# A change to a kernel

A Trainium2 kernel in raw Bass. Each change is traced through the code before it is run; then its result is given, and at the end why.

## The inputs

From the reference program:

~~~python
kernel_name = 'mk_xattn_ffn_d1_seqx_r4_6fd75a'
~~~

The reference program's inputs, by name, type and shape:

~~~text
x: float32 [1, 2048, 256]
ctx_1024: float32 [1, 1601, 256]
mask_BxS2_bk0: bool [1, 1601]
L0_xattn_ln_x_g: float32 [256]
L0_xattn_ln_x_b: float32 [256]
L0_xattn_ln_l_g: float32 [256]
L0_xattn_ln_l_b: float32 [256]
L0_xattn_q_gamma: float32 [64]
L0_xattn_k_gamma: float32 [64]
L0_xattn_W_q: float32 [256, 256]
L0_xattn_W_kv: float32 [256, 512]
L0_xattn_W_out: float32 [256, 256]
L0_xattn_b_out: float32 [256]
L0_ffn_w1: float32 [1024, 256]
L0_ffn_conv_w: float32 [1024, 1, 3]
L0_ffn_conv_b: float32 [1024]
L0_ffn_w2: float32 [256, 1024]
~~~

## The kernel

This version passes the check below. Parts that the changes do not touch are left out, as marked.

~~~python
from contextlib import ExitStack
import numpy as np
import concourse.bass as bass
from concourse import mybir
ALU = mybir.AluOpType
ACT = mybir.ActivationFunctionType
AX = mybir.AxisListType
F32 = mybir.dt.float32
F16 = mybir.dt.float16
BF16 = mybir.dt.bfloat16
I32 = mybir.dt.int32
U8 = mybir.dt.uint8
P = 128
ROUND = 12582912.0
HALF_AT = 1536.0
# ... lines 16 to 18 left out
QUANT_EPS = 1e-5
# ... lines 20 to 23 left out
class Chain:
    def __init__(self, engine, sem, before=0, passed=None):
        self.engine, self.sem, self.before, self.n, self.passed = engine, sem, before, 0, passed
    def __call__(self, instruction):
        self.n += 1
        instruction.then_inc(self.sem, 1)
        self.engine.wait_ge(self.sem, self.before + self.n)
        if self.passed is not None:
            self.engine.sem_inc(self.passed, 1)
# ... lines 33 to 37 left out
):
    S, D = x.shape[1], x.shape[2]
# ... lines 40 to 43 left out
    HID = w1.shape[0]
    T = S // P
# ... lines 46 to 51 left out
    NT = 2 * (XP + CP)
    QUAD = 4
    HP = H // 2
    OW = DH + 1
    CHUNK = 4 * P
    NCH = S // CHUNK
    SUB = CHUNK // P
    VW = 2 * DH + 1
    BT = 2
    BC = BT * P
    NB = T // BT
    FB = 4 * P
    NF = S // FB
    FT = FB // P
# ... lines 66 to 70 left out
    with es:
        def sb(name, shape, dt):
            return es.enter_context(nc.sbuf_tensor(name, shape, dt))
        def sem(name):
            return es.enter_context(nc.semaphore(name))
# ... lines 76 to 80 left out
        xs = sb("xs", [P, NT, D], F32)
# ... lines 82 to 98 left out
        ones = sb("ones", [P, P], F32)
# ... lines 100 to 118 left out
        fst = sb("fst", [P, 4, 6], F32)
        fmv = sb("fmv", [P, 4, 2], F32)
        frs = sb("frs", [P, 2, 4], F32)
        fq = sb("fq", [P, 3, 4], F32)
        fu = sb("fu", [P, 4, FT], F32)
        edges = sb("edges", [P, J, 2], F32)
        shifts = sb("shifts", [P, 3], F32)
        arena = sb("arena", [P, 11268], F32)
        at = [0]
        def view(words):
            at[0] += words
            assert at[0] <= arena.shape[1]
            return arena[:, at[0] - words:at[0]]
# ... lines 132 to 150 left out
        y_late = [y, probf[:, 0:2 * D].rearrange("p (t d) -> p t d", t=2)]
# ... lines 152 to 166 left out
        uq = [qf[:, 2 * HID + n * HID // 2:2 * HID + (n + 1) * HID // 2].bitcast(F16) for n in range(2)]
        ores = [cbuf[:, (2 + n) * BT * D:(3 + n) * BT * D].rearrange("p (t d) -> p t d", t=BT) for n in range(2)]
        probh = arena[:, 0:QUAD * 2 * CHUNK].bitcast(BF16).rearrange("p (k e c two) -> p k e c two", k=QUAD, e=2, two=2)[:, :, :, :, 1]
        names = """w_norm w_rest w_proj mask_in w_ffn pairs_in ident_ready consts zero_ready count_step
            count_ready scale_ready limit_ready max_ps max_step max_taken qst_ready kq_ready shift_col shift_ps
            shift_ready kb_ready col_in stats_step rstd_step rstd_ready z_ready zt_ready
            lnt_ready kc_ready v_ps proj_ready raw_ready vhi_ready vlo_ready sq_ready ss_ready rms_ready qkn_ready
            qkt_ready kh_ready kl_ready qh_ready ql_ready wabs_ready wsum_ps wmean_step
# ... lines 175 to 181 stand in the diff
        scores_ready = [sem(f"scores_ready{j}") for j in range(QUAD)]
        exp_done = [sem(f"exp_done{j}") for j in range(QUAD)]
        rest_ready = [sem(f"rest_ready{j}") for j in range(QUAD)]
# ... lines 185 to 190 stand in the diff
        block = es.enter_context(nc.Block())
        pq = bank[0].rearrange("p (t g c) -> p t g c", t=2, g=HP)
        zt = bank[1].rearrange("p (k t c) -> p k t c", k=KD, t=2)
# ... lines 194 to 199 left out
        uqt = [t[:, 0:512].bitcast(F16) for t in ut]
# ... lines 201 to 204 left out
        def product_bank(n, t):
            return ob[t % 2 if n == NF - 1 else 0]
        row_banks = [(bx[:, :], by[:, :]), (bank[0], bank[1]), (bank[4], bank[5])]
# ... lines 208 to 217 stand in the diff
        def quads_of(engine):
            engine.wait_ge(s["count_ready"], 1)
            return engine.value_load(counti[64:65, 0:1], min_val=1, max_val=CP // 2) + XP // 2
# ... lines 221 to 247 left out
        def _(sp):
            sp.dma_start(xs[:, 0:2, :], xt[:, 0:2, :]).then_inc(d_x[0], 16)
            sp.dma_start(wqkv[:, :, 0:INNER], w_q.rearrange("(k p) n -> p k n", p=P)).then_inc(s["w_proj"], 16)
            sp.dma_start(wqkv[:, :, INNER:3 * INNER], w_kv.rearrange("(k p) n -> p k n", p=P)).then_inc(s["w_proj"], 16)
            for n in range(1, XP):
                sp.dma_start(xs[:, 2 * n:2 * n + 2, :], xt[:, 2 * n:2 * n + 2, :]).then_inc(d_x[n], 16)
# ... lines 254 to 261 left out
            sp.dma_start(xs[0:CREST, T + 2 * CFULL, :], crow[0:CREST, :]).then_inc(d_c[CFULL], 16)
# ... lines 263 to 270 left out
            for d in d_x + d_c:
                sp.wait_ge(d, 16)
                sp.sem_inc(s["pairs_in"], 1)
            nq = quads_of(sp)
            def stage_keys(g, n, i, first=False):
                for pr in range(2):
                    if not first:
                        wait(sp, scores_ready[2 * pr + 1], n)
                        sp.sem_inc(s["passed"], 1)
                    sp.dma_start(kst[:, pr, :, :, :], kk[:, g, bass.ds(i * QUAD + 2 * pr, 2), :, :]).then_inc(k_staged[pr], 16)
            def stage_queries(c, g):
                cols = bass.ds(c * CHUNK, CHUNK)
                sp.dma_start(qs[:, g, 0, :], qh[:, g, cols]).then_inc(q_staged[g], 16)
                sp.dma_start(qs[:, g, 1, :], ql[:, g, cols]).then_inc(q_staged[g], 16)
# ... lines 285 to 292 left out
            sp.sem_inc(s["passed"], 1)
# ... lines 294 to 298 left out
            sp.sem_inc(s["passed"], 1)
# ... lines 300 to 319 left out
            for n in range(NB - 1):
                sp.wait_ge(s["res_ready"], n * BT + BT)
                sp.dma_start(outt[:, n * BT:(n + 1) * BT, :], ores[n % 2]).then_inc(stored[n % 2], 16)
            for t in range(BT):
                sp.wait_ge(s["res_ready"], (NB - 1) * BT + t + 1)
                sp.dma_start(outt[:, (NB - 1) * BT + t:(NB - 1) * BT + t + 1, :], ores[1][:, t:t + 1, :]).then_inc(stored[1], 16)
            sp.wait_ge(stored[0], 16 * (NB // 2))
            sp.wait_ge(stored[1], 16 * (NB // 2 - 1 + BT))
        @block.gpsimd
        def _(pool):
# ... lines 330 to 332 left out
            g.affine_select(out=ident[:], in_=ident[:], compare_op=ALU.not_equal, fill=1.0, base=0,
# ... lines 334 to 336 left out
            g.memset(halves[:], -0.5).then_inc(s["consts"], 1)
            g.memset(ones[:], 1.0).then_inc(s["consts"], 1)
            g.memset(one16[:], 1.0).then_inc(s["consts"], 1)
            g.memset(shifts[:, 0:1], ROUND_HALF).then_inc(s["consts"], 1)
            g.memset(shifts[:, 1:2], -HALF_AT).then_inc(s["consts"], 1)
            g.memset(shifts[:, 2:3], ROUND).then_inc(s["consts"], 1)
            pool.wait_ge(s["consts"], 6)
            def norm_scale(n, kind):
                wait(pool, "stats_step", 4 * n + 4)
                wait(pool, "z_ready", n)
                pool.sem_inc(s["passed"], 1)
                if kind == "latent":
                    g.tensor_scalar(rs[:, 0, :], mv[:, :, 1], 1.0 + LN_EPS, LN_EPS * LN_EPS, ALU.mult, ALU.add).then_inc(s["rstd_step"], 1)
                else:
                    g.tensor_scalar(rs[:, 0, :], mv[:, :, 1], LN_EPS, None, ALU.add).then_inc(s["rstd_step"], 1)
                pool.wait_ge(s["rstd_step"], n + 1)
                pool.sem_inc(s["passed"], 1)
                g.tensor_tensor(rs[:, 1, :], rs[:, 0, :], halves[:, 0:2], ALU.pow).then_inc(s["rstd_ready"], 1)
            def heads_scale(n, g0):
# ... lines 356 to 358 left out
                g.tensor_tensor(f[2], f[0], halves[:, :].rearrange("p (t g) -> p t g", t=2)[:, :, g0:], ALU.pow).then_inc(s["rms_ready"], 1)
# ... lines 360 to 369 left out
            def prep_scale(b, cols=slice(0, 2)):
                pool.wait_ge(s["prep_step"], 4 * b + 4)
                pool.sem_inc(s["passed"], 1)
# ... lines 373 to 381 stand in the diff
                pool.wait_ge(s["w_rest"], 64)
                step = Chain(pool, s["bias_step"], 0)
                step(g.tensor_copy(bparts[:, 0, :], bout[:, 0, :]))
                step(g.tensor_tensor(bout[:, 1, :], bout[:, 0, :], bparts[:, 0, :], ALU.subtract))
                step(g.tensor_copy(bparts[:, 1, :], bout[:, 1, :]))
                step(g.tensor_tensor(bout[:, 0, :], bout[:, 1, :], bparts[:, 1, :], ALU.subtract))
                step(g.tensor_copy(bparts[:, 2, :], bout[:, 0, :]))
                for i in range(3):
                    last = g.tensor_scalar(bparts[:, i, :], bparts[:, i, :], ident[0:3, i:i + 1], None, ALU.mult)
                step(last)
                step(g.tensor_tensor(bparts[:, 0, :], bparts[:, 0, :], bparts[:, 1, :], ALU.add))
                step(g.tensor_tensor(bparts[:, 3, :], bparts[:, 0, :], bparts[:, 2, :], ALU.add))
# ... lines 394 to 408 left out
        def _(dve):
# ... lines 410 to 426 left out
            def key_bias():
                dve.wait_ge(s["col_in"], 16 * (CFULL + 1))
                e.tensor_scalar(kb[:, T:NT], mcol[:, :], -MASKED, MASKED + SHIFT, ALU.mult, ALU.add).then_inc(s["kb_ready"], 1)
            def gamma_product():
# ... lines 431 to 436 left out
                e.tensor_scalar(counti[64:65, 1:2], grow[64:65, DH:DH + 1], float(DH) ** 0.5, SAFE,
                                ALU.mult, ALU.is_gt).then_inc(s["limit_ready"], 1)
# ... lines 439 to 441 left out
            def stats(n):
# ... lines 443 to 448 left out
                dve.sem_inc(s["passed"], 1)
                for t in range(2):
                    e.bn_stats(st[:, t, :], token_tile(n, t)).then_inc(s["stats_step"], 1)
                for t in range(2):
                    dve.wait_ge(s["stats_step"], n * 4 + 2)
                    dve.sem_inc(s["passed"], 1)
# ... lines 455 to 462 left out
            def squares(n, g0):
# ... lines 464 to 466 left out
                e.tensor_scalar(ss[:, 0, :].rearrange("p (t g) -> p t g", t=2)[:, :, g0:],
                                ss[:, 1, :].rearrange("p (t g) -> p t g", t=2)[:, :, g0:],
                                1.0 / DH, RMS_EPS * RMS_EPS, ALU.mult, ALU.max).then_inc(s["ss_ready"], 1)
            def v_low(n):
                wait(dve, "vhi_ready", n + 1)
                slots = bass.ds(2 * n, 2)
                e.tensor_tensor(v[:, slots, :, DH + 1:VW], pv, v[:, slots, :, 0:DH], ALU.subtract).then_inc(s["vlo_ready"], 1)
# ... lines 474 to 481 left out
            def k_low(n):
                wait(dve, "kh_ready", n + 1)
                slots = kk[:, :, bass.ds(2 * n, 2), :, :]
                e.tensor_tensor(slots[:, :, :, 1, :], pk.rearrange("p t g c -> p g t c"), slots[:, :, :, 0, :], ALU.subtract).then_inc(s["kl_ready"], 1)
            def q_low(n):
                wait(dve, "qh_ready", n + 1)
                cols = bass.ds(n * 2 * P, 2 * P)
# ... lines 489 to 522 left out
                dve.sem_inc(s["passed"], 1)
# ... lines 524 to 532 left out
            with dve.If(unsafe(dve) > 0):
# ... lines 534 to 540 left out
                for hp in range(HP):
                    with dve.Fori(0, T) as t:
                        cols = bass.ds(t * P, P)
# ... lines 544 to 551 left out
                                dve.sem_inc(s["passed"], 1)
# ... lines 553 to 577 left out
            def weights_summed(n):
                dve.wait_ge(s["w_ffn"], 32)
                half = (w1raw, w2raw)[n // 2][:, n % 2 * (HID * D // P // 2):(n % 2 + 1) * (HID * D // P // 2)]
                e.tensor_reduce(wsum[:, n:n + 1], half, AX.X, ALU.add, apply_absolute_value=True).then_inc(s["wabs_ready"], 1)
# ... lines 582 to 585 left out
            def weights_mean():
# ... lines 587 to 590 left out
                e.reciprocal(wmean[:, 2:4], wmean[:, 0:2]).then_inc(s["wmean_ready"], 2)
# ... lines 592 to 597 left out
            def sums_inverted(v):
                dve.wait_ge(s["out_ready"], v + 1)
                e.reciprocal(rec[:, :, :], wide[:, :, :, DH]).then_inc(s["rec_step"], 1)
            def heads_weighed(v, c, hp):
                dst = att[:, bass.ds(c * SUB, SUB), hp * 2 * DH:(hp + 1) * 2 * DH].rearrange("p s (e d) -> p e s d", e=2)
                dve.wait_ge(s["rec_step"], v + 1)
                dve.sem_inc(s["passed"], 1)
                for eh in range(2):
                    last = e.tensor_tensor(dst[:, eh, :, :], wide[:, eh, :, 0:DH],
                                           rec[:, eh, :].rearrange("p (s a) -> p s a", a=1).to_broadcast([P, SUB, DH]), ALU.mult)
                last.then_inc(s["heads_done"], 1)
# ... lines 609 to 616 left out
            def tile_of(b, t):
                return xs[:, bass.ds(b * 2 + t, 1), :].rearrange("p a d -> p (a d)")
            def add_attention(b):
                dve.wait_ge(s["y_ps"], b + 1)
                e.tensor_tensor(pair_of_tiles(b), rows_bank(b)[1].rearrange("p (t d) -> p t d", t=2), pair_of_tiles(b), ALU.add).then_inc(s["x1_ready"], 1)
            def row_stats(b, c0=0):
                dve.wait_ge(s["x1_ready"], b + 1)
                dve.sem_inc(s["passed"], 1)
                for t in range(2):
                    e.bn_stats(fst[:, c0 + t, :], tile_of(b, t)).then_inc(s["prep_step"], 1)
            def row_moments(b, c0=0):
                dve.wait_ge(s["prep_step"], 4 * b + 2)
                dve.sem_inc(s["passed"], 1)
                for t in range(2):
                    e.bn_aggr(fmv[:, c0 + t, :], fst[:, c0 + t, :]).then_inc(s["prep_step"], 1)
            def row_normed(b):
                dve.wait_ge(s["rstd2_ready"], b + 1)
                dve.sem_inc(s["passed"], 1)
                for t in range(2):
                    last = e.tensor_scalar(y[:, t, :], tile_of(b, t), fmv[:, t, 0:1], frs[:, 1, t:t + 1], ALU.subtract, ALU.mult)
                last.then_inc(s["row_step"], 1)
            def row_largest(b):
                dve.wait_ge(s["row_step"], 7 * b + 1)
                e.tensor_reduce(fq[:, 0, 0:2], y, AX.X, ALU.max, apply_absolute_value=True).then_inc(s["row_step"], 1)
            def row_scale(b):
                dve.wait_ge(s["row_step"], 7 * b + 2)
                e.tensor_scalar(fq[:, 1, 0:2], fq[:, 0, 0:2], QUANT_EPS, 1.0 / 127.0, ALU.max, ALU.mult).then_inc(s["row_step"], 1)
            def row_inverse(b):
                dve.wait_ge(s["row_step"], 7 * b + 3)
                e.reciprocal(fq[:, 2, 0:2], fq[:, 1, 0:2]).then_inc(s["row_step"], 1)
            def row_rounded(b):
                dve.wait_ge(s["row_step"], 7 * b + 4)
                dve.sem_inc(s["passed"], 1)
                for t in range(2):
                    last = e.tensor_scalar(y[:, t, :], y[:, t, :], fq[:, 2, t:t + 1], ROUND, ALU.mult, ALU.add)
                last.then_inc(s["row_step"], 1)
            def row_scaled_back(b):
                dve.wait_ge(s["row_step"], 7 * b + 5)
                dve.sem_inc(s["passed"], 1)
                for t in range(2):
                    last = e.tensor_scalar(y[:, t, :], y[:, t, :], ROUND, fq[:, 1, t:t + 1], ALU.subtract, ALU.mult)
                last.then_inc(s["row_step"], 1)
            def row_high(b):
                dve.wait_ge(s["row_step"], 7 * b + 6)
                wait(dve, "xd_ps", b)
                e.tensor_copy(dq16[:, 0, :, :], y).then_inc(s["row_step"], 1)
            def row_low(b):
                dve.wait_ge(s["row_step"], 7 * b + 7)
                e.tensor_tensor(dq16[:, 1, :, :], y, dq16[:, 0, :, :], ALU.subtract).then_inc(s["dq_ready"], 1)
# ... lines 666 to 692 left out
            e.memset(xd[:, :, :, S + 1:S + 2], 0.0).then_inc(s["pad_done"], 1)
            with dve.Fori(0, NCH - 1) as c:
                for hp in range(HP):
                    b = c * HP + hp
                    first = nq * (b + HP)
# ... lines 698 to 702 left out
                    with dve.Fori(2, nq - 2) as i:
                        remainders(first + i)
                    remainder(first + nq - 2, 0)
                    row_normed(b)
                    remainder(first + nq - 2, 1)
                    row_largest(b)
                    row_scale(b)
                    remainder(first + nq - 2, 2)
                    row_inverse(b)
                    row_rounded(b)
                    remainder(first + nq - 2, 3)
                    row_scaled_back(b)
                    remainder(first + nq - 1, 0)
                    row_high(b)
# ... lines 717 to 724 stand in the diff
                    c = ct[n % 3][:, j, 1:FB]
                    e.scalar_tensor_tensor(out=c, in0=hb[(n * J + j) % 3][:, 0:FB - 1], scalar=cw[:, j, 0:1], in1=c,
                                           op0=ALU.mult, op1=ALU.add).then_inc(s["left_ready"], 1)
            def right_taps(n, k):
                for j in range(2 * k, 2 * k + 2):
                    dve.wait_ge(s["left_ready"], n * J + j + 1)
                    c = ct[n % 3][:, j, 0:FB - 1]
                    e.scalar_tensor_tensor(out=c, in0=hb[(n * J + j) % 3][:, 1:FB], scalar=cw[:, j, 2:3], in1=c,
                                           op0=ALU.mult, op1=ALU.add).then_inc(s["taps_done"], 1)
            def edge_products(n):
                dve.wait_ge(s["edge_ps"], n + 1)
                e.tensor_tensor(edges[:, :, :], edge_bank(n), cw[:, :, 0:3:2], ALU.mult).then_inc(s["edge_step"], 1)
            def edge_taps(n, k):
                js = slice(2 * k, 2 * k + 2)
                dve.wait_ge(s["edge_step"], n + 1)
                dve.wait_ge(s["taps_done"], n * J + 2 * k + 2)
                c = ct[n % 3][:, js, 0:FB:FB - 1]
                e.tensor_tensor(c, c, edges[:, js, :], ALU.add).then_inc(s["edge_done"], 1)
            def largest(n, t):
# ... lines 744 to 752 stand in the diff
                dve.wait_ge(s["scale_back"], m + 1)
                dve.wait_ge(s["o_ps"], m + 1)
# ... lines 755 to 774 stand in the diff
                e.tensor_scalar(fq[:, 1, 2 * i:2 * i + 2], fq[:, 0, 2 * i:2 * i + 2], QUANT_EPS, 1.0 / 127.0, ALU.max, ALU.mult).then_inc(late_step[i], 1)
            def late_inverted(i):
                dve.wait_ge(late_step[i], 3)
                e.reciprocal(fq[:, 2, 2 * i:2 * i + 2], fq[:, 1, 2 * i:2 * i + 2]).then_inc(late_inverse[i], 1)
            def late_scaled_back(i):
                dve.wait_ge(late_rounded[i], 1)
                for t in range(2):
                    c = 2 * i + t
                    last = e.tensor_scalar(y_late[i][:, t, :], y_late[i][:, t, :], ROUND, fq[:, 1, c:c + 1], ALU.subtract, ALU.mult)
                last.then_inc(late_step[i], 1)
            def late_high(i):
                dve.wait_ge(late_step[i], 4)
                e.tensor_copy(dq_late[i][:, 0, :, :], y_late[i]).then_inc(late_step[i], 1)
            def late_low(i):
# ... lines 789 to 794 stand in the diff
            right_taps(0, 1)
            add_attention(NB - 2)
            edge_taps(0, 0)
            edge_taps(0, 1)
# ... lines 799 to 816 stand in the diff
            edge_taps(0, 3)
            late_scaled_back(0)
            late_high(0)
# ... lines 820 to 823 left out
            for n in range(1, NF):
                for k in range(FT):
                    left_taps(n, k)
                    if k == 1:
# ... lines 828 to 846 stand in the diff
            a_ = nc.scalar
            with nc.allow_non_contiguous_dma(reason="a few hundred numbers, one per partition"):
                for i, (gain, bias) in enumerate(((ln_l_g, ln_l_b), (ln_x_g, ln_x_b))):
                    act.dma_start(lng[:, i, :, 0], gain.rearrange("(k p) -> p k", p=P)).then_inc(s["w_norm"], 16)
                    act.dma_start(lng[:, i, :, 1], bias.rearrange("(k p) -> p k", p=P)).then_inc(s["w_norm"], 16)
# ... lines 852 to 856 left out
            act.wait_ge(s["consts"], 1)
            a_.activation(largest_score[:, 0:1], halves[:, 0:1], ACT.Exp)
# ... lines 859 to 865 left out
            def gains(n, kind, par):
                wait(act, "zt_ready", n + 1)
                wait(act, "proj_ready", n - 1)
                for k in range(KD):
                    last = a_.activation(lnt[par][:, k, :, :], zt[:, k, :, :], ACT.Identity,
                                         scale=lng[:, kind, k, 0:1], bias=lng[:, kind, k, 1:2])
                last.then_inc(s["lnt_ready"], 1)
            def square(n, g0, par):
                wait(act, "raw_ready", n + 1)
                wait(act, "ss_ready", 2 * n)
                a_.activation(sq[:, :, g0:, :], raw[par][:, :, g0:, :], ACT.Square).then_inc(s["sq_ready"], 1)
            def k_high(n):
                wait(act, "qkt_ready", n + 1)
                a_.activation(kk[:, :, bass.ds(2 * n, 2), 0, :], pk.rearrange("p t g c -> p g t c"), ACT.Copy).then_inc(s["kh_ready"], 1)
            def v_high(n):
                wait(act, "v_ps", n + 1)
                a_.activation(v[:, bass.ds(2 * n, 2), :, 0:DH], pv, ACT.Copy).then_inc(s["vhi_ready"], 1)
            def q_high(n):
                cols = bass.ds(n * 2 * P, 2 * P)
                a_.activation(qh[:, :, cols].rearrange("p g (t c) -> p g t c", t=2), pq.rearrange("p t g c -> p g t c"),
                              ACT.Copy, scale=gq[:, 3:4]).then_inc(s["qh_ready"], 1)
# ... lines 887 to 907 left out
            def weights_rounded(w, half):
                src = (w1raw, w2raw)[w][:, half * (HID * D // P // 2):(half + 1) * (HID * D // P // 2)]
                act.wait_ge(s["wmean_ready"], 2)
                a_.activation(src, src, ACT.Identity, scale=wmean[:, 2 + w:3 + w], bias=shifts[:, 0:1]).then_inc(s["wround_ready"], 1)
            def weights_t(w, half):
                act.wait_ge(s["wt_ps"], w + 1)
                dst = w1t[:, half, :] if w == 0 else w2t[:, half * 4:(half + 1) * 4, :].rearrange("p j d -> p (j d)")
                a_.activation(dst, (bx if half == 0 else by)[:, :].bitcast(F16), ACT.Identity, bias=shifts[:, 1:2]).then_inc(s["wt_ready"], 1)
            def exponential(n, i, j):
                act.wait_ge(scores_ready[j], n + 1)
                act.sem_inc(s["passed"], 1)
                a_.activation(prob[:, j, :, :], sc[j % 2][:, :, :], ACT.Exp, bias=kb[:, bass.ds(i * QUAD + j, 1)]).then_inc(exp_done[j], 1)
# ... lines 920 to 922 left out
            def heads_t(b):
                act.wait_ge(s["ot_ps"], b + 1)
                a_.activation(ot.rearrange("p t k c -> p (t k c)"), rows_bank(b)[0], ACT.Copy).then_inc(s["ot_ready"], 1)
# ... lines 926 to 952 left out
            with act.Fori(0, NCH - 1) as c:
                for hp in range(HP):
                    b = c * HP + hp
                    first = nq * (b + HP)
# ... lines 957 to 964 left out
            def center(n, j):
                act.wait_ge(s["h_ps"], n * J + j + 1)
                if n > 2:
                    act.wait_ge(s["ut_ps"], (n - 2) * FT)
                a_.activation(ct[n % 3][:, j, :], hb[(n * J + j) % 3], ACT.Identity, scale=cw[:, j, 1:2],
                              bias=cb[:, j:j + 1]).then_inc(s["center_ready"], 1)
# ... lines 971 to 973 left out
            def silu(n, k):
                act.wait_ge(s["edge_done"], n * FT + k + 1)
                c = ct[n % 3][:, 2 * k:2 * k + 2, :]
                a_.activation(c, c, ACT.Silu).then_inc(s["u_ready"], 1)
            def quantize(n, t):
                m = n * FT + t
                act.wait_ge(s["uscale_ready"], m + 1)
                wait(act, "uqt_ps", m - 1)
                a_.activation(uf[t % 2], ut[turned(n, t)], ACT.Identity, scale=fu[:, 2, t:t + 1], bias=shifts[:, 0:1]).then_inc(s["uf_ready"], 1)
            def whole(n, t):
                m = n * FT + t
                act.wait_ge(s["uqt_ps"], m + 1)
                wait(act, "o_ps", m - 1)
                a_.activation(uq[t % 2], uqt[turned(n, t)], ACT.Identity, bias=shifts[:, 1:2]).then_inc(s["uq_ready"], 1)
            def late_heads_t(i):
# ... lines 989 to 994 stand in the diff
                    last = a_.activation(y_late[i][:, t, :], y_late[i][:, t, :], ACT.Identity, scale=fq[:, 2, 2 * i + t:2 * i + t + 1], bias=shifts[:, 2:3])
                last.then_inc(late_rounded[i], 1)
# ... lines 997 to 999 left out
            center(0, 2)
            center(0, 3)
# ... lines 1002 to 1012 stand in the diff
            silu(0, 3)
            center(1, 1)
            rows_t(NB - 2)
            center(1, 2)
            rows_t(NB - 1)
            for n in range(1, NF):
                center_ahead(n, 3)
                center_ahead(n, 4)
                quantize(n - 1, 0)
                whole(n - 1, 0)
                center_ahead(n, 5)
                center_ahead(n, 6)
                quantize(n - 1, 1)
                silu(n, 0)
                silu(n, 1)
                center_ahead(n, 7)
                whole(n - 1, 1)
# ... lines 1030 to 1048 stand in the diff
            t_ = nc.tensor
            pe.wait_ge(s["ident_ready"], 3)
            pe.wait_ge(s["consts"], 6)
            pe.wait_ge(s["w_proj"], 32)
            def transpose_z(n):
                wait(pe, "z_ready", n + 1)
                wait(pe, "lnt_ready", n)
                for k in range(KD):
                    for t in range(2):
# ... lines 1058 to 1099 left out
            def last_keys(i):
                n = nq * 2 - 2 + i
                pe.wait_ge(s["qkn_ready"], n + 1)
                pe.sem_inc(s["passed"], 1)
# ... lines 1104 to 1107 left out
            def weights_total():
                pe.wait_ge(s["wabs_ready"], 4)
                t_.matmul(bx[:, 0:4], ones[:, :], wsum[:, :], start=True, stop=True).then_inc(s["wsum_ps"], 1)
# ... lines 1111 to 1126 left out
            pe.sem_inc(s["passed"], 1)
            pe.wait_ge(s["raw_ready"], nq * 2)
            pe.sem_inc(s["passed"], 1)
            def all_operands():
                pe.wait_ge(s["kl_ready"], nq * 2)
                pe.sem_inc(s["passed"], 1)
                pe.wait_ge(s["vlo_ready"], nq * 2)
                pe.sem_inc(s["passed"], 1)
            vt = vs[:, :].rearrange("p (t n) -> p t n", n=VW)
            def largest_scores():
# ... lines 1137 to 1139 left out
                for hp in range(HP):
                    with pe.Fori(0, T) as t:
                        pe.wait_ge(s["qst_ready"], t + hp * T + 1)
                        pe.sem_inc(s["passed"], 1)
                        for eh in range(2):
                            m = (t + hp * T) * 2 + eh
                            rows = slice(eh * DH, (eh + 1) * DH)
                            with pe.Fori(0, nq) as i:
                                pe.wait_ge(s["kq_ready"], nq * m + i + 1)
                                pe.sem_inc(s["passed"], 1)
                                for n, (q_, k_) in enumerate(((0, 0), (1, 0), (0, 1))):
                                    t_.matmul(bank[0], qst[rows, q_, :], kqs[rows, k_, :], start=(n == 0), stop=False)
                                t_.matmul(bank[0], ones[64:65, :], mqs[64:65, :], start=False, stop=True).then_inc(s["max_ps"], 1)
# ... lines 1153 to 1155 left out
            def score(c, hp, n, j, shifted, begins=False):
                if begins:
                    pe.wait_ge(q_staged[hp], c * 32 + 32)
                    pe.sem_inc(s["passed"], 1)
                if j % 2 == 0:
                    pe.wait_ge(k_staged[j // 2], n * 16 + 16)
                    pe.sem_inc(s["passed"], 1)
                wait(pe, exp_done[(j + 2) % QUAD], n + j // 2)
                pe.sem_inc(s["passed"], 1)
# ... lines 1165 to 1174 left out
            def values(hp, n, i, j, first, last_tile):
                pe.wait_ge(rest_ready[j], n + 1)
                for eh in range(2):
                    row = vt[:, bass.ds(i * (QUAD * H) + j * H + hp * 2 + eh, 1), :].rearrange("p a n -> p (a n)")
                    for sub in range(SUB):
                        hi = probh[:, j, eh, sub * P:(sub + 1) * P]
                        lo = rest[:, j, eh, sub * P:(sub + 1) * P]
                        o = heads[:, eh, sub * OW:(sub + 1) * OW]
                        t_.matmul(o, hi, row[:, 0:OW], start=first and sub == 0, stop=False, skip_group_check=True)
# ... lines 1184 to 1190 stand in the diff
                    wait(pe, "x1_ready", ahead)
                    bias_first(ahead)
                if first:
                    wait(pe, "heads_done", unit)
                if first and isinstance(unit, int) and unit == 0:
                    pe.wait_ge(s["kl_ready"], nq * 2 - 1)
                    pe.sem_inc(s["passed"], 1)
                    pe.wait_ge(s["vlo_ready"], nq * 2)
                    pe.sem_inc(s["passed"], 1)
                values(hp, n, i, 0, first, False)
                values(hp, n, i, 1, False, False)
                if between is not None:
                    between[0](between[1])
                c_, hp_ = (c, hp) if nxt in (None, ()) else nxt
# ... lines 1205 to 1210 stand in the diff
                pe.wait_ge(s["ost_ready"], b + 1)
                wait(pe, "xd_ready", b)
                for t in range(2):
# ... lines 1214 to 1224 left out
            def transpose_rows(b):
                pe.wait_ge(s["dq_ready"], b + 1)
                for t in range(2):
                    for k in range(KD):
                        for w in range(2):
# ... lines 1230 to 1235 stand in the diff
                if not shifted:
                    last_keys(0)
                for hp in range(HP):
                    base = nq * hp
                    quad(0, hp, hp, base, 0, True, None, shifted, (last_keys, 1) if hp == 0 and not shifted else None)
                    for i in range(1, 3 - hp):
                        quad(0, hp, hp, base + i, i, False, None, shifted)
                    with pe.Fori(3 - hp, nq - 1 - hp) as i:
                        quad(0, hp, hp, base + i, i, False, None, shifted)
                    if hp == 1:
                        transpose_weights(0)
                        quad(0, hp, hp, base + nq - 2, nq - 2, False, None, shifted)
                        transpose_weights(1)
                    quad(0, hp, hp, base + nq - 1, nq - 1, False, (0, 1) if hp == 0 else (1, 0), shifted).then_inc(s["out_ready"], 1)
# ... lines 1250 to 1252 left out
                def unit(cc, hp, nxt):
                    c = cc + 1
                    b = cc * HP + hp
                    base = nq * (b + HP)
                    quad(c, hp, b + HP, base, 0, True, None, shifted, ahead=b)
                    pe.wait_ge(s["wt_ready"], 4)
                    transpose_heads(b)
                    quad(c, hp, b + HP, base + 1, 1, False, None, shifted, (out_project, b))
# ... lines 1261 to 1267 stand in the diff
            def hidden(n, j):
                m = n * J + j
                pe.wait_ge(s["xd_ready"], min(NB - 2, 2 * n + 2) if n < NF - 1 else NB)
                wait(pe, "taps_done", m - 2)
                q = 0
                for k in range(KD):
                    for w in range(2):
                        last = t_.matmul(hb[m % 3], w1t[:, k, j * P:(j + 1) * P], xd[:, k, w, n * FB + 1:n * FB + 1 + FB],
                                         start=(q == 0), stop=(q == 3))
                        q += 1
                last.then_inc(s["h_ps"], 1)
# ... lines 1279 to 1281 left out
            def hidden_edges(n):
                pe.wait_ge(s["xd_ready"], min(NB, 2 * n + 3) if n else NB - 2)
                if n == 1:
                    pe.wait_ge(s["x1_ready"], NB)
                elif n > 1:
                    pe.wait_ge(s["uf_ready"], (n - 1) * FT)
# ... lines 1288 to 1295 left out
            def tokens_first(n, t):
                m = n * FT + t
                if m < 2:
                    pe.wait_ge(s["x1_ready"], NB - 1 + m)
                    pe.wait_ge(s["xd_ready"], NB - 1 + m)
# ... lines 1301 to 1307 stand in the diff
            def hidden_first(n, t):
                m = n * FT + t
                pe.wait_ge(s["uf_ready"], m + 1)
                for j in range(J):
                    last = t_.transpose(uqt[turned(n, t)][:, j * P:(j + 1) * P], uf[t % 2].bitcast(F16)[:, 2 * j * P:2 * (j + 1) * P:2], ident16[:, :])
# ... lines 1313 to 1319 stand in the diff
                for j in range(J):
                    last = t_.matmul(product_bank(n, t), uq[t % 2][:, j * P:(j + 1) * P], w2t[:, j, :], start=(j == 0), stop=(j == J - 1))
                last.then_inc(s["o_ps"], 1)
            def late_heads_first(i):
                b = NB - 2 + i
                pe.wait_ge(s["heads_done"], NCH * HP)
# ... lines 1326 to 1337 left out
            def late_rows_first(i):
                b = NB - 2 + i
# ... lines 1340 to 1343 left out
                            at_ = ((t * KD + k) * 2 + w) * P
                            last = t_.transpose(rows_bank(b)[0].bitcast(F16)[:, at_:at_ + P], dq_late[i][:, w, t, k * P:(k + 1) * P], ident16[:, :])
                last.then_inc(s["xd_ps"], 1)
# ... lines 1347 to 1354 stand in the diff
                late_heads_first(1)
                hidden(0, 3)
                late_project(0)
                hidden(0, 4)
                hidden(0, 5)
                late_project(1)
                hidden(0, 6)
                hidden(0, 7)
                hidden(1, 0)
# ... lines 1364 to 1371 left out
            hidden(1, 2)
# ... lines 1373 to 1375 left out
            for n in range(1, NF):
                for k in range(FT):
                    tokens_first(n - 1, k)
                    if k > 0:
                        hidden_first(n - 1, k - 1)
                    elif n > 1:
                        hidden_first(n - 2, FT - 1)
                    hidden_ahead(n, 2 * k + 3)
# ... lines 1384 to 1401 stand in the diff
            hidden_first(NF - 1, 3)
            second_product(NF - 1, 2)
            second_product(NF - 1, 3)
# ... lines 1405 to 1422 left out
~~~

## The check

Each version is built for the chip and then run in the instruction-level simulator with its race detector on. The run must end, and the outputs must be finite and agree with the reference within bounds. A version can fail by a data race, a semaphore race, a deadlock, NaN or inf, wrong values, a read of memory that it has not written, or a refusal by the build. The simulator fills memory that was never written with NaN and refuses most reads of bytes that still belong to an earlier tile.

## Change 1, to the kernel above

~~~diff
--- before.py
+++ after.py
@@ -175,7 +175,7 @@
             wmean_ready wround_ready wq_ready wt_ps wt_ready out_ready rec_step
             heads_done ost_ready ot_ps ot_ready y_ps bias_step bias_ready x1_ready prep_step rstd2_step
             rstd2_ready dq_ready xd_ps xd_ready h_ps edge_ps center_ready left_ready taps_done edge_step edge_done
-            u_ready row_step ut_ps scale_step scale_back uscale_ready uf_ready uqt_ps uq_ready o_ps res_ready pad_done passed""".split()
+            u_ready row_step ut_ps scale_step scale_pool scale_back uscale_ready uf_ready uqt_ps uq_ready uq_late0 uq_late1 o_ps res_ready pad_done passed""".split()
         s = {n: sem(n) for n in names}
         d_x = [sem(f"x_in{i}") for i in range(XP)]
         d_c = [sem(f"c_in{i}") for i in range(CFULL + 1)]
@@ -185,6 +185,7 @@
         k_staged = [sem(f"k_staged{i}") for i in range(2)]
         q_staged = [sem(f"q_staged{i}") for i in range(HP)]
         late_step = [sem(f"late_step{i}") for i in range(2)]
+        late_normed = [sem(f"late_normed{i}") for i in range(2)]
         late_inverse = [sem(f"late_inverse{i}") for i in range(2)]
         late_rounded = [sem(f"late_rounded{i}") for i in range(2)]
         stored = [sem(f"stored{i}") for i in range(2)]
@@ -208,10 +209,20 @@
         def rows_bank(b):
             return row_banks[max(0, b - NB + 3) if isinstance(b, int) else 0]
         def turned(n, t):
-            return (n * FT + t) % 2 if n < NF - 1 else t % 3
+            return (n * FT + t) % 2 if n < NF - 1 else (2, 0, 1, 2)[t]
+        by_dve = [(NF - 2) * FT + 3, (NF - 1) * FT + 2]
+        def taken(m):
+            if m in by_dve:
+                return s[f"uq_late{by_dve.index(m)}"], 1
+            return s["uq_ready"], m + 1 - sum(k < m for k in by_dve)
         def turned_before(n, t):
             m = n * FT + t
-            return m - 2 if n < NF - 1 or t < 2 else m - 3
+            if n < NF - 1:
+                return m - 2
+            return (-1, m - 3, m - 3, m - 3)[t]
+        BY_POOL = (NF - 1) * FT - 1
+        def steps_before(m):
+            return m + max(0, m - BY_POOL)
         def wait(engine, name, value):
             if not isinstance(value, int) or value > 0:
                 engine.wait_ge(s[name] if isinstance(name, str) else name, value)
@@ -373,9 +384,17 @@
                 step = Chain(pool, s["rstd2_step"], b, s["passed"])
                 step(g.tensor_scalar(frs[:, 0, cols], fmv[:, cols, 1], LN_EPS, None, ALU.add))
                 g.tensor_tensor(frs[:, 1, cols], frs[:, 0, cols], halves[:, 0:2], ALU.pow).then_inc(s["rstd2_ready"], 1)
+            def inverse_scale(m, t):
+                pool.wait_ge(s["scale_step"], steps_before(m) + 1)
+                g.tensor_scalar(fu[:, 1, t:t + 1], fu[:, 0, t:t + 1], QUANT_EPS, 1.0 / 127.0, ALU.max, ALU.mult).then_inc(s["scale_pool"], 1)
+                pool.wait_ge(s["scale_pool"], m + 1)
+                g.tensor_tensor(fu[:, 2, t:t + 1], ones[:, 0:1], fu[:, 1, t:t + 1], ALU.divide).then_inc(s["uscale_ready"], 1)
             def scale_back(n, t):
                 m = n * FT + t
-                pool.wait_ge(s["scale_step"], 2 * m + 2)
+                if m < BY_POOL:
+                    inverse_scale(m, t)
+                else:
+                    pool.wait_ge(s["scale_step"], steps_before(m) + 2)
                 wait(pool, "res_ready", m - FT + 1)
                 g.tensor_tensor(fu[:, 3, t:t + 1], fu[:, 1, t:t + 1], wmean[:, 1:2], ALU.mult).then_inc(s["scale_back"], 1)
             def split_bias():
@@ -717,8 +736,6 @@
                     row_low(b)
                     for j in range(1, QUAD):
                         remainder(first + nq - 1, j)
-            sums_inverted(NCH * HP - 1)
-            heads_weighed(NCH * HP - 1, NCH - 1, HP - 1)
             def left_taps(n, k):
                 for j in range(2 * k, 2 * k + 2):
                     dve.wait_ge(s["center_ready"], n * J + j + 1)
@@ -744,9 +761,11 @@
                 m = n * FT + t
                 dve.wait_ge(s["ut_ps"], m + 1)
                 e.tensor_reduce(fu[:, 0, t:t + 1], ut[turned(n, t)], AX.X, ALU.max, apply_absolute_value=True).then_inc(s["scale_step"], 1)
-                dve.wait_ge(s["scale_step"], 2 * m + 1)
+                if m < BY_POOL:
+                    return
+                dve.wait_ge(s["scale_step"], steps_before(m) + 1)
                 e.tensor_scalar(fu[:, 1, t:t + 1], fu[:, 0, t:t + 1], QUANT_EPS, 1.0 / 127.0, ALU.max, ALU.mult).then_inc(s["scale_step"], 1)
-                dve.wait_ge(s["scale_step"], 2 * m + 2)
+                dve.wait_ge(s["scale_step"], steps_before(m) + 2)
                 e.reciprocal(fu[:, 2, t:t + 1], fu[:, 1, t:t + 1]).then_inc(s["uscale_ready"], 1)
             def result(n, t):
                 m = n * FT + t
@@ -755,20 +774,23 @@
                 wait(dve, stored[m // BT % 2], m // BT // 2 * 16)
                 e.scalar_tensor_tensor(out=ores[m // BT % 2][:, m % BT, :], in0=product_bank(n, t), scalar=fu[:, 3, t:t + 1], in1=xs[:, m, :],
                                        op0=ALU.mult, op1=ALU.add).then_inc(s["res_ready"], 1)
+            def whole(n, t):
+                m = n * FT + t
+                dve.wait_ge(s["uqt_ps"], m + 1)
+                dve.wait_ge(s["o_ps"], m - 1)
+                e.tensor_scalar(uq[t % 2], uqt[turned(n, t)], -HALF_AT, None, ALU.add).then_inc(taken(m)[0], 1)
             def result_before(n, k):
                 if k > 1:
                     result(n, k - 2)
                 elif n > 0:
                     result(n - 1, k + 2)
-            def late_normed(i):
+            def late_shift(i):
                 b = NB - 2 + i
                 dve.wait_ge(s["rstd2_ready"], b + 1)
-                for t in range(2):
-                    c = 2 * i + t
-                    last = e.tensor_scalar(y_late[i][:, t, :], tile_of(b, t), fmv[:, c, 0:1], frs[:, 1, c:c + 1], ALU.subtract, ALU.mult)
-                last.then_inc(late_step[i], 1)
+                cols = slice(2 * i, 2 * i + 2)
+                e.scalar_tensor_tensor(out=fq[:, 1, cols], in0=fmv[:, cols, 0], scalar=-1.0, in1=frs[:, 1, cols], op0=ALU.mult, op1=ALU.mult).then_inc(late_step[i], 1)
             def late_largest(i):
-                dve.wait_ge(late_step[i], 1)
+                dve.wait_ge(late_normed[i], 1)
                 e.tensor_reduce(fq[:, 0, 2 * i:2 * i + 2], y_late[i], AX.X, ALU.max, apply_absolute_value=True).then_inc(late_step[i], 1)
             def late_scale(i):
                 dve.wait_ge(late_step[i], 2)
@@ -789,6 +811,8 @@
                 dve.wait_ge(late_step[i], 5)
                 e.tensor_tensor(dq_late[i][:, 1, :, :], y_late[i], dq_late[i][:, 0, :, :], ALU.subtract).then_inc(s["dq_ready"], 1)
             left_taps(0, 0)
+            sums_inverted(NCH * HP - 1)
+            heads_weighed(NCH * HP - 1, NCH - 1, HP - 1)
             right_taps(0, 0)
             edge_products(0)
             left_taps(0, 1)
@@ -799,18 +823,18 @@
             row_stats(NB - 2, 0)
             row_moments(NB - 2, 0)
             left_taps(0, 2)
+            late_shift(0)
             right_taps(0, 2)
-            late_normed(0)
             add_attention(NB - 1)
             row_stats(NB - 1, 2)
+            edge_taps(0, 2)
+            row_moments(NB - 1, 2)
             late_largest(0)
-            edge_taps(0, 2)
             late_scale(0)
-            row_moments(NB - 1, 2)
             left_taps(0, 3)
             late_inverted(0)
+            late_shift(1)
             right_taps(0, 3)
-            late_normed(1)
             late_largest(1)
             late_scale(1)
             late_inverted(1)
@@ -828,19 +852,24 @@
                         edge_products(n)
                         edge_taps(n, 0)
                     right_taps(n, k)
+                    if n == NF - 1 and k == FT - 1:
+                        edge_taps(n, k)
                     result_before(n - 1, k)
-                    if k == FT - 1:
+                    if n < NF - 1 and k == FT - 1:
                         edge_taps(n, k)
                     largest(n - 1, k)
                     if 0 < k < FT - 1:
                         edge_taps(n, k)
             largest(NF - 1, 0)
+            largest(NF - 1, 1)
+            whole(NF - 2, 3)
             result(NF - 2, 2)
-            largest(NF - 1, 1)
+            largest(NF - 1, 2)
             result(NF - 2, 3)
-            largest(NF - 1, 2)
             largest(NF - 1, 3)
-            for t in range(FT):
+            result(NF - 1, 0)
+            whole(NF - 1, 2)
+            for t in range(1, FT):
                 result(NF - 1, t)
         @block.scalar
         def _(act):
@@ -989,6 +1018,13 @@
                 b = NB - 2 + i
                 act.wait_ge(s["ot_ps"], b + 1)
                 a_.activation(ot_late[i].rearrange("p t k c -> p (t k c)"), rows_bank(b)[0], ACT.Copy).then_inc(s["ot_ready"], 1)
+            def late_norm(i):
+                b = NB - 2 + i
+                act.wait_ge(late_step[i], 1)
+                for t in range(2):
+                    c = 2 * i + t
+                    last = a_.activation(y_late[i][:, t, :], xs[:, b * 2 + t, :], ACT.Identity, scale=frs[:, 1, c:c + 1], bias=fq[:, 1, c:c + 1])
+                last.then_inc(late_normed[i], 1)
             def late_rounding(i):
                 act.wait_ge(late_inverse[i], 1)
                 for t in range(2):
@@ -1002,11 +1038,13 @@
             late_heads_t(1)
             center(0, 4)
             center(0, 5)
+            late_norm(0)
             center(0, 6)
             silu(0, 0)
             silu(0, 1)
             center(0, 7)
             late_rounding(0)
+            late_norm(1)
             silu(0, 2)
             center(1, 0)
             late_rounding(1)
@@ -1030,19 +1068,23 @@
                 quantize(n - 1, 2)
                 center_ahead(n, 8)
                 silu(n, 2)
+                if n == NF - 1:
+                    break
                 whole(n - 1, 2)
                 center_ahead(n, 9)
                 silu(n, 3)
                 quantize(n - 1, 3)
                 center_ahead(n, 10)
                 whole(n - 1, 3)
+            silu(NF - 1, 3)
+            whole(NF - 2, 2)
+            quantize(NF - 2, 3)
             quantize(NF - 1, 0)
+            quantize(NF - 1, 1)
             whole(NF - 1, 0)
-            quantize(NF - 1, 1)
+            whole(NF - 1, 1)
             quantize(NF - 1, 2)
-            whole(NF - 1, 1)
             quantize(NF - 1, 3)
-            whole(NF - 1, 2)
             whole(NF - 1, 3)
         @block.tensor
         def _(pe):
@@ -1184,7 +1226,7 @@
                         t_.matmul(o[:, 0:DH], hi, row[:, OW:VW], start=False, stop=False, skip_group_check=True)
                         mm = t_.matmul(o, lo, row[:, 0:OW], start=False, stop=last_tile, skip_group_check=True)
                 return mm
-            def quad(c, hp, unit, n, i, first, nxt, shifted, between=None, ahead=None):
+            def quad(c, hp, unit, n, i, first, nxt, shifted, between=None, ahead=None, then=None):
                 score(c, hp, n, 2, shifted)
                 score(c, hp, n, 3, shifted)
                 if ahead is not None:
@@ -1205,6 +1247,8 @@
                 if nxt != ():
                     score(c_, hp_, n + 1, 0, shifted, nxt is not None)
                     score(c_, hp_, n + 1, 1, shifted)
+                if then is not None:
+                    then(n)
                 values(hp, n, i, 2, False, False)
                 return values(hp, n, i, 3, False, nxt is not None)
             def transpose_heads(b):
@@ -1230,6 +1274,12 @@
                             at_ = ((t * KD + k) * 2 + w) * P
                             last = t_.transpose(rows_bank(b)[0].bitcast(F16)[:, at_:at_ + P], dq16[:, w, t, k * P:(k + 1) * P], ident16[:, :])
                 last.then_inc(s["xd_ps"], 1)
+            def first_products(n):
+                for j in (1, 3):
+                    pe.wait_ge(exp_done[j], n + 1)
+                    pe.sem_inc(s["passed"], 1)
+                hidden(0, 0)
+                hidden(0, 1)
             def attention(shifted):
                 score(0, 0, 0, 0, shifted, True)
                 score(0, 0, 0, 1, shifted)
@@ -1261,7 +1311,8 @@
                     quad(c, hp, b + HP, base + 2, 2, False, None, shifted)
                     with pe.Fori(3, nq - 1) as i:
                         quad(c, hp, b + HP, base + i, i, False, None, shifted)
-                    quad(c, hp, b + HP, base + nq - 1, nq - 1, False, nxt, shifted, (transpose_rows, b)).then_inc(s["out_ready"], 1)
+                    quad(c, hp, b + HP, base + nq - 1, nq - 1, False, nxt, shifted, (transpose_rows, b),
+                         then=first_products if nxt == () else None).then_inc(s["out_ready"], 1)
                 for cc in range(NCH - 1):
                     unit(cc, 0, (cc + 1, 1))
                     unit(cc, 1, (cc + 2, 0) if cc < NCH - 2 else ())
@@ -1301,7 +1352,8 @@
                 if t == 1 and n < NF - 1:
                     pe.wait_ge(s["edge_step"], n + 2)
                 pe.wait_ge(s["u_ready"], n * FT + FT)
-                wait(pe, "uq_ready", turned_before(n, t) + 1)
+                if turned_before(n, t) >= 0:
+                    pe.wait_ge(*taken(turned_before(n, t)))
                 for j in range(J):
                     last = t_.transpose(ut[turned(n, t)][:, j * P:(j + 1) * P], ct[n % 3][:, j, t * P:(t + 1) * P], ident[:, :])
                 last.then_inc(s["ut_ps"], 1)
@@ -1313,7 +1365,7 @@
                 last.then_inc(s["uqt_ps"], 1)
             def second_product(n, t):
                 m = n * FT + t
-                pe.wait_ge(s["uq_ready"], m + 1)
+                pe.wait_ge(*taken(m))
                 wait(pe, "res_ready", m - (n == NF - 1 and t > 0))
                 if m == 0:
                     pe.wait_ge(s["edge_step"], 1)
@@ -1347,8 +1399,6 @@
             def first_block():
                 pe.wait_ge(s["xd_ready"], NB - 2)
                 pe.wait_ge(s["pad_done"], 1)
-                hidden(0, 0)
-                hidden(0, 1)
                 hidden(0, 2)
                 hidden_edges(0)
                 late_heads_first(0)
@@ -1384,18 +1434,21 @@
                     hidden_ahead(n, 2 * k + 4)
                     if k == 0 and n > 1:
                         hidden_edges(n)
+                    if n == NF - 1 and k == FT - 1:
+                        continue
                     if k > 0:
                         second_product(n - 1, k - 1)
                     elif n > 1:
                         second_product(n - 2, FT - 1)
             tokens_first(NF - 1, 0)
+            tokens_first(NF - 1, 1)
+            second_product(NF - 2, 2)
             hidden_first(NF - 2, 3)
-            tokens_first(NF - 1, 1)
-            second_product(NF - 2, 3)
             hidden_first(NF - 1, 0)
             tokens_first(NF - 1, 2)
+            hidden_first(NF - 1, 1)
             tokens_first(NF - 1, 3)
-            hidden_first(NF - 1, 1)
+            second_product(NF - 2, 3)
             second_product(NF - 1, 0)
             hidden_first(NF - 1, 2)
             second_product(NF - 1, 1)
~~~

### Trace

1. The diff in order:
 - Names: `scale_pool`, `uq_late0`, `uq_late1` and the pair `late_normed` are new semaphores.
 - `turned` / `turned_before`: the last block uses `ut` slots 2,0,1,2. `taken`, `by_dve`, `BY_POOL` and `steps_before` give new counts.
 - Pool: `inverse_scale` writes `fu[:,1]` and `fu[:,2]` and increments `scale_pool` and `uscale_ready`.
 - DVE: `sums_inverted` / `heads_weighed` move after `left_taps(0, 0)`; `largest` stops early for `m < BY_POOL`; DVE gains `whole` and `late_shift`; the tail is reordered.
 - ACT: `late_norm`, a `break` in the last trip, a new tail.
 - PE: `first_products` runs before the last two `values`; the waits use `taken`; the tail is reordered.

2. Slots. FT=4; write L=(NF-1)*4. Blocks before the last alternate `ut[0]`, `ut[1]`. For m=L, slot 2 has no earlier `ut` user, so -1 means no wait; `u_ready` at `n * FT + FT` still puts the whole hidden stage first. m=L+1 takes slot 0 and waits for L-2, its last user. m=L+2 takes slot 1 and waits for L-1. m=L+3 takes slot 2 and waits for L. All four match.

3. Counts of `taken`. `by_dve` is L-1 and L+2. ACT's `whole` on L-2 brings `uq_ready` to L-1, on L to L, on L+1 to L+1, on L+3 to L+2. The formula gives L+1-1=L, L+2-1=L+1 and L+4-2=L+2. The two DVE results have semaphores of their own, each waited at 1. The counts agree.

4. Could the tails deadlock? `silu(NF-1, 3)` needs `edge_taps(NF-1, 3)`, which now comes before `result_before` and `largest(NF-2, 3)`. PE's `tokens_first(NF-1, 1)` needs `whole(NF-2, 2)`, which ACT runs before the next quantize. DVE `whole(NF-2, 3)` needs `hidden_first(NF-2, 3)`, after `second_product(NF-2, 2)`, whose `res_ready` needs only `result(NF-2, 1)`. `second_product(NF-2, 3)` needs `result(NF-2, 2)`, placed after that DVE `whole`. `second_product(NF-1, 2)` needs DVE `whole(NF-1, 2)`, which follows `result(NF-1, 0)`, whose product PE has already issued. No cycle appears.

5. `uq` reuse: DVE `whole` at L-1 writes `uq[1]` after `o_ps` L-2, so product L-3 is done. At L+2 it writes `uq[0]` after `o_ps` L+1, so product L is done. ACT's `whole(L+1)` waits for `o_ps` L, so the DVE-written `uq[1]` has been consumed. Reading PSUM and writing fp16 to SBUF is legal for VectorE.

6. `scale_step`: one increment per m below BY_POOL=L-1, two from there. Before m=L-1: L-1. Before m=L: L+1, and `steps_before(L)` is L+1. Before L+3: L+7, and the formula gives L+3+4. Correct. Pool's `scale_pool` wait at m+1 orders its read of `fu[:,1]`. Its operands are in SBUF, so the PSUM ban is not touched.

7. `fu` reuse: rows 0 to 2 at m+4 must follow ACT's quantize and Pool's reads for m. For m=L no `taken` wait exists, but PE has passed `hidden_first(NF-2, 2)`, which needed `uf_ready` for L-2. For L+3, `hidden_first(NF-2, 3)` precedes. DVE writes to row 1 follow the result of m-4, which waited for `scale_back`. Closed.

8. Late path: `late_shift` puts -mean*rstd in `fq[:,1]` and makes `late_step` 1; ACT waits 1 and sets `late_normed`; `late_largest` waits that and makes 2; `late_scale` overwrites `fq[:,1]` only afterwards. Then 3, 4, 5 match the later waits. Scale and bias are `[P,1]` operands. Sound.

9. `first_products`: score tiles are freed by `exp_done[1]` and `exp_done[3]` at n+1, and no next scores are issued with `nxt == ()`. `hidden(0, 0)` waits for `xd_ready` 2, which covers columns 1 to 512; the padding column S+1 is not read, so losing the `pad_done` wait here is harmless. ACT's `center(0, 0)` may now write `ct[0]` while PE still reads `probh` for the last two `values`; the line allocating `ct` is left out, so overlap is not shown. DVE's moved `sums_inverted` waits on `out_ready`, which PE reaches without it.

10. `uscale_ready` had only DVE increments. Now Pool gives those for m=0 to L-2, and DVE gives L-1 onward through `e.reciprocal(...).then_inc(s["uscale_ready"], 1)`. ACT's `quantize(NF-2, 2)`, m=L-2, waits for `m + 1`, which is L-1. The intended increments are Pool's L-1. Is DVE's first increment ordered after Pool's last?

11. DVE's `largest(NF-2, 3)` waits for `ut_ps` L. PE's `tokens_first(NF-2, 3)` waits for `taken(L-3)`, that is `whole(NF-2, 1)`, which ACT issues before `quantize(NF-2, 2)`. PE's `hidden_first(NF-2, 2)`, which does need that quantize, comes after this `tokens_first` in the k=3 trip, so it lends no order.

12. Other DVE waits before that increment: `left_taps(NF-1, 3)` needs centers 6 and 7, and ACT runs `center_ahead(n, 7)` before `quantize(n - 1, 2)`. `edge_taps(NF-1, 3)` needs only DVE steps. `result(NF-2, 1)` needs `scale_back` L-2, which Pool increments for m=L-3 before starting `inverse_scale` for L-2, and `o_ps` for L-3. DVE's own `scale_step` waits concern its own increments. Nothing printed orders DVE behind Pool's `divide` for L-2.

13. So with Pool delayed after its L-2 increments, DVE can supply number L-1, and ACT would pass with `fu[:,2,2]` not yet written. In ordinary timing Pool's two one-column operations probably finish far ahead, so values would be right, yet the wait can be met by either engine's increment. The separate `uq_late` semaphores avoid exactly this on the `uq` path; `uscale_ready` has no such split.

14. Forecast: counts, slots and queue order hold up. The first fault found is the shared `uscale_ready`: increments from two engines, unordered at the hand-over, meeting ACT's wait at L-1. A semaphore race is expected. The possible overlap of `ct[0]` with the probabilities is secondary and rests on lines left out.

Verdict before the run: it fails with a semaphore race (chance of passing: 27 in 100).

### Result

The version was refused by the build.

~~~text
AssertionError: tensor_tensor on nc.gpsimd: divide with in0 dt.float32, in1 dt.float32 and out dt.float32 has no Pool-engine datapath: with a floating-point out the Pool engine runs only pow, or add, subtract and mult on floating-point inputs (neuron-cc: NCC_IBIR766 "the Pool engine only supports pow/add/subtract/mult for float TensorTensor", or NCC_IXCG966 / NCC_IXCG083 when in0 is a 32- or 64-bit integer); use nc.vector.tensor_tensor
  line 339, in xattn_ffn: @block.gpsimd
  line 426, in _: scale_back(n, t)
  line 395, in scale_back: inverse_scale(m, t)
  line 391, in inverse_scale: g.tensor_tensor(fu[:, 2, t:t + 1], ones[:, 0:1], fu[:, 1, t:t + 1], ALU.divide).then_inc(s["uscale_ready"], 1)
~~~

## Trying a fix

The message says that the Pool engine has no datapath for `divide` in a float32 `tensor_tensor`; it runs only pow, add, subtract and mult there. The change set this off with the `ALU.divide` line in `inverse_scale`, reached through `scale_back`. The repair here supplies a reciprocal on Pool: `pow` with exponent -1, the op that `norm_scale` already uses with -0.5. No printed constant is -1, so `shifts` gains a column, filled by a seventh `consts` step. The build stopped before the race of steps 10 to 13 could show. Pool's last `uscale_ready` increment, number L-1, and DVE's first are unordered, while ACT waits for L-1. A DVE wait for that count before its first `reciprocal` orders them and keeps one semaphore.

~~~diff
--- before.py
+++ after.py
@@ -123,5 +123,5 @@
         fu = sb("fu", [P, 4, FT], F32)
         edges = sb("edges", [P, J, 2], F32)
-        shifts = sb("shifts", [P, 3], F32)
+        shifts = sb("shifts", [P, 4], F32)
         arena = sb("arena", [P, 11268], F32)
         at = [0]
@@ -352,5 +352,6 @@
             g.memset(shifts[:, 1:2], -HALF_AT).then_inc(s["consts"], 1)
             g.memset(shifts[:, 2:3], ROUND).then_inc(s["consts"], 1)
-            pool.wait_ge(s["consts"], 6)
+            g.memset(shifts[:, 3:4], -1.0).then_inc(s["consts"], 1)
+            pool.wait_ge(s["consts"], 7)
             def norm_scale(n, kind):
                 wait(pool, "stats_step", 4 * n + 4)
@@ -389,5 +390,5 @@
                 g.tensor_scalar(fu[:, 1, t:t + 1], fu[:, 0, t:t + 1], QUANT_EPS, 1.0 / 127.0, ALU.max, ALU.mult).then_inc(s["scale_pool"], 1)
                 pool.wait_ge(s["scale_pool"], m + 1)
-                g.tensor_tensor(fu[:, 2, t:t + 1], ones[:, 0:1], fu[:, 1, t:t + 1], ALU.divide).then_inc(s["uscale_ready"], 1)
+                g.tensor_tensor(fu[:, 2, t:t + 1], fu[:, 1, t:t + 1], shifts[:, 3:4], ALU.pow).then_inc(s["uscale_ready"], 1)
             def scale_back(n, t):
                 m = n * FT + t
@@ -767,4 +768,6 @@
                 e.tensor_scalar(fu[:, 1, t:t + 1], fu[:, 0, t:t + 1], QUANT_EPS, 1.0 / 127.0, ALU.max, ALU.mult).then_inc(s["scale_step"], 1)
                 dve.wait_ge(s["scale_step"], steps_before(m) + 2)
+                if m == BY_POOL:
+                    dve.wait_ge(s["uscale_ready"], m)
                 e.reciprocal(fu[:, 2, t:t + 1], fu[:, 1, t:t + 1]).then_inc(s["uscale_ready"], 1)
             def result(n, t):
~~~

`pow` is on the list the message allows, and the new column is written before Pool's wait at 7. The DVE wait cannot block: Pool's scale for L-2 needs `scale_step` L-1, raised one trip earlier. Risks are a few more SBUF bytes, `pow` rounding differently from `reciprocal`, and the possible overlap of `ct[0]` with the probabilities once `first_products` runs early, which only left-out lines decide. Passing is somewhat more likely than not. Chance of passing: 66 in 100.

The patched version passed the check.

The run confirms that `pow` with -1.0 builds on Pool and that the values stay within bounds; the patched version was not run on a chip. It cures the fault and keeps the inversion on Pool. No run proves the need of the DVE wait on `uscale_ready`; the argument for it is the order read in steps 10 to 13. It gives up DVE's freedom to run past Pool there; a separate semaphore for DVE's increments would be another way.

## Why change 1 failed

The rule comes from the message: with a floating-point output, Pool's `tensor_tensor` is limited to a short list of operations, and division is not on it. Before the change `largest` did every inversion on DVE with `e.reciprocal`, so Pool never had to divide. The assertion fires while the kernel is being traced, before anything is simulated. No run reported a race on `uscale_ready`.

On a chip. The build refuses this version, so no program exists and nothing reaches a chip.

The trace in hindsight. Step 6 stopped short; its counts and its remark on memory hold. It examined `inverse_scale` and closed its legality with "Its operands are in SBUF, so the PSUM ban is not touched." Memory was checked; the operation was assumed to exist on Pool. The line ends in `ALU.divide`, while the other printed Pool `tensor_tensor` lines use only `ALU.pow`, `ALU.subtract`, `ALU.add` and `ALU.mult`, and the printed reciprocals are on DVE (`e.reciprocal`). That contrast was a strong hint rather than proof; the list of operations appears in the message.

Steps 10 to 13 found a separate weakness, two engines incrementing `uscale_ready` with no printed order at the hand-over. The patched version adds a DVE wait there, so whether the check would have reported a race stays open. Step 14 ranked it as met first, but a refusal by the build precedes any race, so a check of the operation in every new instruction had to come before the ordering argument.

To carry over. When a change moves arithmetic to the Pool engine, check the ALU operation of each new `tensor_tensor` against what that engine runs for a float output, not only where its operands live. `ALU.divide` is refused there, while `ALU.pow` with -1.0 is accepted.
